# A change to a kernel

A Trainium2 kernel in Tile for eight cores. Each change is traced through the code before it is run; then its result is given, and at the end why.

## The inputs

From the reference program:

~~~python
kernel_name = 'mk_rec_standalone_d1_rec_r8_aebe8f'
_drawn_inputs = setup_float32
def setup_float32(seed: int=0):
    np.random.seed(seed)
    _w = jnp.asarray
    def _rec_inputs():
        import jax
        import jax.numpy as jnp
        _rk = jax.random.key(0)
        r_w_features = jax.random.uniform(jax.random.fold_in(_rk, 1), (1024, 5120), jnp.float32, 0.0, 1)
        r_b_features = jax.random.uniform(jax.random.fold_in(_rk, 2), (1024, 5120), jnp.float32, 0.0, 1)
        r_white_to_move = jax.random.uniform(jax.random.fold_in(_rk, 3), (1024, 1), jnp.float32, 0.0, 0.999707)
        return (r_w_features, r_b_features, r_white_to_move)
    r_w_features, r_b_features, r_white_to_move = _rec_inputs()
    def _L0_rec_setup():
        import jax, jax.numpy as jnp
        import numpy as np
        INPUT_LAYER_SIZE = 5120
        L1, L2, L3 = (256, 32, 32)
        key = jax.random.key(0)
        ks = jax.random.split(key, 12)
        B = 512
        w_features = jax.random.uniform(ks[0], (B, INPUT_LAYER_SIZE), dtype=jnp.float32)
        b_features = jax.random.uniform(ks[1], (B, INPUT_LAYER_SIZE), dtype=jnp.float32)
        white_to_move = jax.random.uniform(ks[2], (B, 1), dtype=jnp.float32)
        s_in = 1.0 / np.sqrt(INPUT_LAYER_SIZE)
        s1 = 1.0 / np.sqrt(2 * L1)
        s2 = 1.0 / np.sqrt(L2)
        s3 = 1.0 / np.sqrt(L3)
        W_in = jax.random.uniform(ks[3], (L1, INPUT_LAYER_SIZE), jnp.float32, -s_in, s_in)
        b_in = jax.random.uniform(ks[4], (L1,), jnp.float32, -s_in, s_in)
        W1 = jax.random.uniform(ks[5], (L2, 2 * L1), jnp.float32, -s1, s1)
        b1 = jax.random.uniform(ks[6], (L2,), jnp.float32, -s1, s1)
        W2 = jax.random.uniform(ks[7], (L3, L2), jnp.float32, -s2, s2)
        b2 = jax.random.uniform(ks[8], (L3,), jnp.float32, -s2, s2)
        W3 = jax.random.uniform(ks[9], (1, L3), jnp.float32, -s3, s3)
        b3 = jax.random.uniform(ks[10], (1,), jnp.float32, -s3, s3)
        return {'w_features': w_features, 'b_features': b_features, 'white_to_move': white_to_move, 'W_in': W_in, 'b_in': b_in, 'W1': W1, 'b1': b1, 'W2': W2, 'b2': b2, 'W3': W3, 'b3': b3}
    _L0_rec_all = _L0_rec_setup()
    _L0_rec_in = {k: v for k, v in _L0_rec_all.items() if k in ('W_in', 'b_in', 'W1', 'b1', 'W2', 'b2', 'W3', 'b3')}
    del _L0_rec_all
    return {'r_w_features': r_w_features, 'r_b_features': r_b_features, 'r_white_to_move': r_white_to_move, 'L0_rec_W_in': _L0_rec_in['W_in'], 'L0_rec_b_in': _L0_rec_in['b_in'], 'L0_rec_W1': _L0_rec_in['W1'], 'L0_rec_b1': _L0_rec_in['b1'], 'L0_rec_W2': _L0_rec_in['W2'], 'L0_rec_b2': _L0_rec_in['b2'], 'L0_rec_W3': _L0_rec_in['W3'], 'L0_rec_b3': _L0_rec_in['b3']}
def setup_float32(seed=0):
    import zlib
    import numpy as np
    out = dict(_drawn_inputs(seed))
    spreads = {}
    factors = {}
    for name, (base, spread) in spreads.items():
        noise = np.random.default_rng([zlib.crc32(name.encode()), seed]).standard_normal(out[name].shape)
        drawn = base * np.exp(spread * noise) if base else spread * noise
        out[name] = jnp.asarray(drawn.astype(out[name].dtype))
    for name, factor in factors.items():
        out[name] = (out[name] * factor).astype(out[name].dtype)
    return out
def setup_inputs():
    return {k: jnp.asarray(v).astype(jnp.bfloat16) for k, v in setup_float32(0).items()}
~~~

## The kernel

This version passes the check below.

~~~python
import concourse.bass as bass
import concourse.tile as tile
from concourse import mybir
from concourse.libnrt import (
    PhysicalAddress,
    get_dma_mask_from_physical,
    logical_to_physical_core_id,
)
from concourse.masks import make_identity
BF = mybir.dt.bfloat16
F32 = mybir.dt.float32
ALU = mybir.AluOpType
AF = mybir.ActivationFunctionType
POOL = mybir.EngineType.Pool
KG = ("core_b", "hbm")
PE = mybir.EngineType.PE
def input_shard_spec():
    return {
        "r_w_features": ("core_a", KG),
        "r_b_features": ("core_a", KG),
        "L0_rec_W_in": (None, KG),
    }
def _peer(arm, rank):
    first = arm.logical - arm.logical % 8
    return logical_to_physical_core_id(first + rank, arm.node_id_4 & 1, trn_type="TRN2")
def _pick(mask, taken, n):
    got = [e for e in range(16) if (mask >> e) & 1 and not (taken >> e) & 1][:n]
    assert len(got) == n
    return sum(1 << e for e in got)
def kernel(tc, ins, outs):
    nc = tc.nc
    feats = (ins["r_w_features"], ins["r_b_features"])
    W = ins["L0_rec_W_in"]
    t = ins["r_white_to_move"]
    out = outs[0]
    NB = 5
    NC = 8
    GROUPS = ((0, 1, 2), (3, 4), (5,), (6,))
    SEM = (0, 1, 2, 2)
    NG = 3
    QR = 16
    GR = [QR * len(cs) for cs in GROUPS]
    with (
        tc.sbuf_pool(name="sb", bufs=1) as sb,
        tc.psum_pool(name="acc", bufs=3) as acc,
        tc.psum_pool(name="ps", bufs=1) as ps,
        tc.manual_schedule(),
    ):
        def load(dst, src, eng=nc.sync):
            eng.dma_start(out=dst, in_=src.rearrange("r (a k) -> a r k", a=4))
        WN = [sb.tile([128, 1280], BF, name="WN0")] + [sb.tile([128, 640], BF, name=f"WN1{i}") for i in range(2)]
        FN = [[sb.tile([128, 640], BF, name=f"FN{c}_{x}") for x in range(2)] for c in range(NC)]
        WT = [sb.tile([128, NB, 128], F32, name=f"WT{h}") for h in range(2)]
        FT = [sb.tile([128, NB, 128], F32, name=f"FT{c}") for c in range(NC)]
        def load_w(h):
            if h == 0:
                load(WN[0][:], W[0:128])
            else:
                load(WN[1][:], W[128:192])
                load(WN[2][:], W[192:256])
        def load_f(c, eng=nc.sync, colours=(0, 1)):
            for x in colours:
                load(FN[c][x][:], feats[x][64 * c : 64 * c + 64], eng)
        load_w(0)
        load_f(0)
        load_w(1)
        load_f(1)
        load_f(2, colours=(0,))
        load_f(3, colours=(0,))
        for c in (4, 7, 5, 6):
            load_f(c)
        zer = sb.tile([128, 512], BF, name="zer")
        nc.vector.memset(zer[:], 0.0)
        ones = sb.tile([1, 256], BF, name="ones")
        nc.vector.memset(ones[:], 1.0)
        dump = sb.tile([1, 256], BF, name="dump")
        nc.scalar.activation(out=dump[:], in_=ones[:], func=AF.Copy)
        def warm(n):
            wps = acc.tile([128, 256], F32, name="pa")
            for i in range(n):
                nc.tensor.matmul(wps[:], zer[:, 0:128], zer[:, 0:256], start=True, stop=True)
        warm(13)
        rvL = [sb.tile([128, 4, 32], BF, name=f"rvL{i}") for i in range(2)]
        fin = sb.tile([1, 2, 512], BF, name="fin")
        hid = sb.tile([128, 4, 80], BF, name="hid")
        h2 = [hid[:, i] for i in range(2)]
        h3 = [hid[:, 2 + i] for i in range(2)]
        W1T = sb.tile([128, 4, 128], BF, name="W1T")
        W23 = sb.tile([128, 2, 128], BF, name="W23")
        W2T, W3T = W23[:, 0], W23[:, 1]
        nc.scalar.activation(out=W1T[:].rearrange("p m o -> p (m o)"), in_=zer[:], func=AF.Copy)
        nc.scalar.activation(out=W23[:].rearrange("p m o -> p (m o)"), in_=zer[:, 0:256], func=AF.Copy)
        nc.vector.memset(hid[:], 0.0)
        nc.vector.memset(hid[32:33], 1.0)
        nil = sb.tile([128, 96], BF, name="nil")
        nc.vector.memset(nil[:], 0.0)
        ident = sb.tile([128, 128], BF, name="ident")
        g = nc.gpsimd
        bin_ = sb.tile([128, 2], BF, name="bin")
        binr = sb.tile([1, 256], BF, name="binr")
        b1c = sb.tile([128, 1], BF, name="b1c")
        tcol = sb.tile([128, 1], BF, name="tcol")
        with nc.allow_non_contiguous_dma(reason="32 biases"):
            g.dma_start(out=binr[:], in_=ins["L0_rec_b_in"][:].unsqueeze(0))
            g.memset(b1c[:], 0.0)
            g.memset(tcol[:], 0.0)
            g.dma_start(out=b1c[0:32, :], in_=ins["L0_rec_b1"][:].unsqueeze(1))
        make_identity(nc, ident[:])
        g.memset(fin[:], 0.0)
        nident = sb.tile([128, 128], BF, name="nident")
        nc.scalar.activation(out=nident[:], in_=ident[:], func=AF.Copy, scale=-1.0)
        hident = sb.tile([128, 128], BF, name="hident")
        nc.scalar.activation(out=hident[:], in_=ident[:], func=AF.Copy, scale=0.5)
        b4 = sb.tile([128, 2], F32, name="b4")
        tN = sb.tile([128, 2], BF, name="tN")
        tNf = sb.tile([128, 2], F32, name="tNf")
        tO = sb.tile([128, 80], F32, name="tO")
        tO2 = sb.tile([128, 32], F32, name="tO2")
        W1N = sb.tile([32, 512], BF, name="W1N")
        late = sb.tile([1, 2], BF, name="late")
        W2N = sb.tile([32, 32], BF, name="W2N")
        rv = [sb.tile([128, 4, 4 * n], BF, name=f"rv{i}") for i, n in enumerate(GR[:2])]
        rvG = sb.tile([128, 2, 4, 4 * QR], BF, name="rvG")
        rv += [rvG[:, n] for n in range(2)]
        load_f(2, g, (1,))
        load_f(3, g, (1,))
        pid = g.partition_id()
        half = (pid // 4) * 512
        tN_row = half + 448
        tq = t[bass.ds(half + (pid % 4) * 16, 7 * 64), :].rearrange("(c r) o -> c r o", r=64)
        with nc.allow_non_contiguous_dma(reason="112 rows"):
            g.dma_start(out=tcol[0:112, :], in_=tq[:, 0:16, :])
        with nc.allow_non_contiguous_dma(reason="64 rows"):
            g.dma_start(
                out=tN[:],
                in_=t[bass.ds(tN_row, 64), :].rearrange("(i u) o -> o i u", u=2).to_broadcast([4, 32, 2]),
            )
        def small_loads():
            nc.sync.dma_start(out=W1N[:], in_=ins["L0_rec_W1"][:, :])
            nc.sync.dma_start(out=W2N[:], in_=ins["L0_rec_W2"][:, :])
            nc.sync.dma_start(out=W2T[32:33, 0:32], in_=ins["L0_rec_b2"][:].unsqueeze(0))
            with nc.allow_non_contiguous_dma(reason="32 weights"):
                nc.sync.dma_start(out=W3T[0:32, 0:1], in_=ins["L0_rec_W3"][:, :].rearrange("o k -> k o"))
            nc.sync.dma_start(out=W3T[32:33, 0:1], in_=ins["L0_rec_b3"][:].unsqueeze(0))
        small_loads()
        def tr_rows(dst, src, n=2):
            nc.vector.transpose(
                out=dst.rearrange("p b (i u) -> p u b i", u=n),
                in_=src.bitcast(F32).rearrange("p (u b j) -> p u b j", u=n, b=NB),
            )
        def tr_w(h):
            if h == 0:
                tr_rows(WT[0][:], WN[0][:], 4)
            else:
                for i in range(2):
                    tr_rows(WT[1][:, :, 64 * i : 64 * i + 64], WN[1 + i][:])
        def tr_f(c, colours=(0, 1)):
            for x in colours:
                tr_rows(FT[c][:, :, 64 * x : 64 * x + 64], FN[c][x][:])
        def bf_view(tile_):
            v = tile_[:].rearrange("p b r -> p (b r)").bitcast(BF)
            return v.rearrange("p (b r e) -> p b e r", b=NB, e=2)
        with tc.collective(
            replica_groups=[list(range(8))],
            shared_outs=[v[:] for v in rv[:2]] + [rvG[:]] + [v[:] for v in rvL] + [fin[:], nil[:]],
            sems=NG + 3,
        ) as cc:
            pa = {}
            fins = (fin[:, :, 0:320], fin[:, :, 320:512])
            def mm(c, h, colours=None):
                if (c, h) not in pa:
                    pa[c, h] = acc.tile([128, 256], F32, name="pa")
                wv, fv = bf_view(WT[h]), bf_view(FT[c])
                for cols in (slice(0, 128),) if colours is None else [slice(64 * x, 64 * x + 64) for x in colours]:
                    for k in range(2 * NB):
                        b, e = divmod(k, 2)
                        nc.tensor.matmul(pa[c, h][:, cols], wv[:, b, e], fv[:, b, e, cols], start=(k == 0), stop=(k == 2 * NB - 1))
            def engines(arm, r, dst, n, taken=0):
                return _pick(get_dma_mask_from_physical(_peer(arm, r), _peer(arm, dst)), taken, n)
            def to(arm, dst, mask, src, ap, sem):
                ph = PhysicalAddress.from_phys(_peer(arm, dst))
                return bass.RemoteDMATransfer(
                    dma_engine_mask=mask, srcs=[src], dsts=[bass.Dst(ap, rid=arm.pa.rid, pnc=ph.pnc, write_sem=sem.sem)]
                )
            def each_core(*sends):
                for arm in tc.SwitchCoreId([POOL], n=512):
                    for send in sends:
                        send(arm, arm.logical % 8)
            def send_group(gi):
                def send(arm, r):
                    A, me = divmod(r, 4)
                    taken, tr = 0, []
                    for d in range(4):
                        m = engines(arm, r, 4 * A + d, 4, taken)
                        taken |= m
                        src = E[gi][:, d].rearrange("p h x i -> p (h x i)")
                        tr.append(to(arm, 4 * A + d, m, src, rv[gi][:, me], cc.sems[SEM[gi]]))
                    cc.remote_dma_fused(tr)
                return send
            def got_groups(*gs):
                cc.wait_inc(cc.sems[SEM[gs[0]]], 16 * len(gs), acquire=[rvG[:] if gi > 1 else rv[gi][:] for gi in gs[:1]])
            def self_signals(*parts):
                def send(arm, r):
                    if r == 0:
                        return
                    me = PhysicalAddress.from_phys(_peer(arm, r)).pnc
                    m = engines(arm, r, r, 16)
                    for k in parts:
                        dst = bass.Dst(
                            nil[:, 16 * k + 16 : 16 * k + 32], rid=arm.pa.rid, pnc=me, write_sem=cc.sems[NG + 2].sem
                        )
                        cc.remote_dma_fused([bass.RemoteDMATransfer(dma_engine_mask=m, srcs=[nil[:, 0:16]], dsts=[dst])])
                return send
            def send_last(i):
                def send(arm, r):
                    A, me = divmod(r, 4)
                    taken, tr = 0, []
                    for d in range(4):
                        m = engines(arm, r, 4 * A + d, 4, taken)
                        taken |= m
                        tr.append(to(arm, 4 * A + d, m, EL[i][:, d], rvL[i][:, me], cc.sems[NG + i]))
                    cc.remote_dma_fused(tr)
                return send
            def got_last(i):
                cc.wait_inc(cc.sems[NG + i], 16, acquire=[rvL[i][:]])
            def send_y(i, y, chunks):
                def send(arm, r):
                    A, me = divmod(r, 4)
                    taken, tr = 0, []
                    for j, c in enumerate(chunks):
                        m = engines(arm, r, 0, 1, taken)
                        taken |= m
                        at = 64 * j + QR * me
                        tr.append(to(arm, 0, m, y[:, QR * j : QR * j + QR], fins[i][:, A, at : at + QR], cc.sems[NG + 2]))
                    cc.remote_dma_fused(tr)
                return send
            def got_y():
                cc.wait_inc(cc.sems[NG + 2], 8 * 8, acquire=[fin[:]])
            E = [sb.tile([128, 4, 2, 2, n], BF, name=f"E{i}") for i, n in enumerate(GR)]
            EL = [sb.tile([128, 4, 32], BF, name=f"EL{i}") for i in range(2)]
            def evac(c, h):
                if c == 7:
                    nc.scalar.activation(
                        out=EL[h][:].rearrange("p q (x i) -> p q x i", x=2),
                        in_=pa[c, h][:, 0:128].rearrange("p (x q i) -> p q x i", x=2, q=4),
                        func=AF.Copy,
                    )
                    return
                gi = [i for i, cs in enumerate(GROUPS) if c in cs][0]
                at = QR * GROUPS[gi].index(c)
                nc.scalar.activation(
                    out=E[gi][:, :, h, :, at : at + QR].rearrange("p q x i -> p x q i"),
                    in_=pa[c, h][:, 0:128].rearrange("p (x q i) -> p x q i", x=2, q=4),
                    func=AF.Identity,
                    bias=b4[:, h : h + 1],
                )
            NM = GR[2] + GR[3]
            NR = [GR[0] + GR[1], NM + QR]
            S0 = sb.tile([128, 4, NR[0]], F32, name="S0")
            S1 = [ps.tile([128, 2, NM], F32, name=f"S1{j}") for j in range(2)]
            S2 = ps.tile([128, 4, QR], F32, name="S2")
            s2 = [sb.tile([128, 2, 4 * GR[i]], F32, name=f"s2{i}") for i in range(2)]
            H1 = {}
            Y = [sb.tile([1, NR[i]], BF, name=f"y{i}") for i in range(2)]
            u0 = sb.tile([128, 2, NR[0]], F32, name="u0")
            d0 = sb.tile([128, 2, NR[0]], F32, name="d0")
            def sum0(i, eng, between=lambda: None):
                o = sum(GR[:i])
                eng.tensor_tensor(s2[i][:], rv[i][:, 0:2], rv[i][:, 2:4], ALU.add)
                between()
                s2v = s2[i][:].rearrange("p s (x i) -> p s x i", x=4)
                eng.tensor_tensor(S0[:, :, o : o + GR[i]], s2v[:, 0], s2v[:, 1], ALU.add)
            def diff0(i, eng):
                o = sum(GR[:i])
                r = slice(o, o + GR[i])
                Sv = S0[:].rearrange("p (h c) r -> p h c r", c=2)
                eng.tensor_tensor(d0[:, :, r], Sv[:, :, 0, r], Sv[:, :, 1, r], ALU.subtract)
            def mix0_scale():
                nc.vector.tensor_tensor(u0[:], d0[:], tO[:].unsqueeze(1).to_broadcast([128, 2, NR[0]]), ALU.mult)
            def reduce1():
                for j, wts in enumerate(((ident, nident), (hident, hident))):
                    o = S1[j][:].rearrange("p h (n i) -> p n h i", n=2)
                    for x in range(2):
                        for s in range(4):
                            v = rvG[:, :, s].rearrange("p n (h x i) -> p n h x i", h=2, x=2)[:, :, :, x]
                            nc.tensor.matmul(o, wts[x][:], v, start=(x == 0 and s == 0), stop=(x == 1 and s == 3))
            def bias2():
                nc.tensor.matmul(
                    S2[:].rearrange("p (x h) i -> p x h i", x=2),
                    ident[:],
                    bin_[:].unsqueeze(1).unsqueeze(3).to_broadcast([128, 2, 2, QR]),
                    start=True,
                    stop=False,
                )
            def reduce2(h):
                o = S2[:].rearrange("p (x h) i -> p h x i", x=2)[:, h]
                for s in range(4):
                    v = rvL[h][:, s].rearrange("p (x i) -> p x i", x=2)
                    nc.tensor.matmul(o, ident[:], v, start=False, stop=(h == 1 and s == 3))
            def clip2():
                nc.vector.tensor_scalar(
                    H1[1][:, :, NM:], S2[:], 0.0, 1.0, ALU.max, ALU.min
                )
            AM = [sb.tile([128, 4, n], BF, name=f"a{i}") for i, n in enumerate((NR[0], NM))]
            for i in range(2):
                H1[i] = sb.tile([128, 4, NR[i]], BF, name=f"h1{i}")
            u1 = sb.tile([128, 2, NM], F32, name="u1")
            def mix0_add():
                Sv = S0[:].rearrange("p (h c) r -> p h c r", c=2)
                nc.vector.tensor_tensor(AM[0][:, 0:2], Sv[:, :, 1], u0[:], ALU.add)
                nc.vector.tensor_tensor(AM[0][:, 2:4], Sv[:, :, 0], u0[:], ALU.subtract)
            def mix1_scale():
                nc.vector.tensor_tensor(u1[:], S1[0][:], tO2[:].unsqueeze(1).to_broadcast([128, 2, NM]), ALU.mult)
            def mix1_add():
                nc.vector.tensor_tensor(AM[1][:, 0:2], S1[1][:], u1[:], ALU.add)
                nc.vector.tensor_tensor(AM[1][:, 2:4], S1[1][:], u1[:], ALU.subtract)
            def clip1(i):
                nc.vector.tensor_scalar(H1[i][:, :, 0 : (NR[0], NM)[i]], AM[i][:], 0.0, 1.0, ALU.max, ALU.min)
            def l1_bias(i):
                nc.tensor.matmul(
                    PL[i][0][:, 0 : NR[i]], ident[:], b1c[:].to_broadcast([128, NR[i]]), start=True, stop=False
                )
            def l1(i):
                for m in range(4):
                    nc.tensor.matmul(PL[i][0][:, 0 : NR[i]], W1T[:, m], H1[i][:, m], start=False, stop=(m == 3))
            def clip(i, layer):
                n = NR[i]
                dst = (h2, h3)[layer - 1][i][0:32, 0:n]
                nc.vector.tensor_scalar(dst, PL[i][layer - 1][0:32, 0:n], 0.0, 1.0, ALU.max, ALU.min)
            def l2(i):
                nc.tensor.matmul(PL[i][1][:, 0 : NR[i]], W2T, h2[i][:, 0 : NR[i]], start=True, stop=True)
            def l3(i):
                nc.tensor.matmul(PL[i][2][:, 0 : NR[i]], W3T, h3[i][:, 0 : NR[i]], start=True, stop=True)
            def ycopy(i):
                src = PL[i][2][0:1, 0 : NR[i]]
                nc.scalar.activation(out=Y[i][:], in_=src, func=AF.Copy)
            def spread_t():
                wp = acc.tile([128, 256], F32, name="pa")[:, 0:112]
                nc.tensor.matmul(wp, tcol[:].to_broadcast([128, 128]), ident[:, 0:112], start=True, stop=True)
                nc.scalar.activation(out=tO[:], in_=wp[:, 0:80], func=AF.Copy)
                nc.scalar.activation(out=tO2[:], in_=wp[:, 80:112], func=AF.Copy, bias=-0.5)
            def small_transposes():
                wp = acc.tile([128, 256], F32, name="pa")[:, 0:128]
                for m in range(4):
                    nc.tensor.matmul(
                        wp[:, 32 * m : 32 * m + 32], W1N[:, 128 * m : 128 * m + 128], ident[0:32, 0:32], start=True, stop=True
                    )
                nc.scalar.activation(out=W1T[:, :, 0:32], in_=wp.rearrange("p (m o) -> p m o", m=4), func=AF.Copy)
            def add7(x):
                nc.vector.tensor_tensor(X7[x][:], FN[7][1 - x][:], p7[:], (ALU.add, ALU.subtract)[x])
            def tr7(x):
                tr_rows(FT[7][:, :, 64 * x : 64 * x + 64], X7[x][:])
            def scale7(u):
                k = slice(320 * u, 320 * u + 320)
                nc.scalar.activation(out=p7[:, k], in_=d7[:, k], func=AF.Copy, scale=tNf[:, u : u + 1])
            def bias_columns():
                wp = acc.tile([128, 256], F32, name="pa")[:, 0:2]
                for h in range(2):
                    nc.tensor.matmul(
                        wp[:, h : h + 1], binr[:, 128 * h : 128 * h + 128], ones[:, 0:1], start=True, stop=True
                    )
                nc.scalar.activation(out=bin_[:], in_=wp, func=AF.Copy)
                nc.scalar.activation(out=b4[:], in_=wp, func=AF.Copy, scale=0.25)
            d7 = sb.tile([128, 640], BF, name="d7")
            p7 = sb.tile([128, 640], BF, name="p7")
            X7 = [sb.tile([128, 640], BF, name=f"X7{x}") for x in range(2)]
            PLL = [ps.tile([128, 512], F32, name=f"PL{i}") for i in range(2)]
            PL = [[p[:, 128 * j : 128 * j + 128] for j in range(3)] for p in PLL]
            def chunk(c):
                for h in range(2):
                    mm(c, h)
                    evac(c, h)
            def by_colour(c):
                for x in range(2):
                    for h in range(2):
                        mm(c, h, (x,))
                for h in range(2):
                    evac(c, h)
            bias_columns()
            warm(4)
            for i in range(2):
                l1_bias(i)
            bias2()
            warm(2)
            tr_w(0)
            tr_f(0)
            tr_w(1)
            mm(0, 0, (0, 1))
            evac(0, 0)
            mm(0, 1)
            evac(0, 1)
            tr_f(1)
            by_colour(1)
            tr_f(2, (1, 0))
            each_core(self_signals(0, 1, 2))
            mm(2, 0, (1, 0))
            evac(2, 0)
            mm(2, 1)
            evac(2, 1)
            tr_f(3, (1, 0))
            nc.scalar.activation(out=tNf[:], in_=tN[:], func=AF.Copy)
            spread_t()
            chunk(3)
            tr_f(4)
            nc.vector.tensor_tensor(d7[:], FN[7][0][:], FN[7][1][:], ALU.subtract)
            tr_f(5)
            for h in range(2):
                mm(4, h)
                scale7(h)
                evac(4, h)
            nc.gpsimd.tensor_copy(late[:], FN[5][0][0:1, 0:2])
            each_core(send_group(0), send_group(1))
            got_groups(0)
            sum0(0, nc.gpsimd)
            diff0(0, nc.gpsimd)
            by_colour(5)
            tr_f(6, (0,))
            add7(0)
            tr_f(6, (1,))
            add7(1)
            tr7(0)
            tr7(1)
            by_colour(6)
            mm(7, 0, (0, 1))
            evac(7, 0)
            mm(7, 1)
            evac(7, 1)
            each_core(self_signals(3), send_group(2), send_group(3), send_last(0), send_last(1))
            small_transposes()
            got_groups(1)
            sum0(1, nc.vector, lambda: nc.vector.transpose(out=W2T[0:32, 0:32], in_=W2N[:]))
            diff0(1, nc.vector)
            mix0_scale()
            mix0_add()
            got_groups(2, 3)
            got_last(0)
            got_last(1)
            reduce1()
            mix1_scale()
            clip1(0)
            mix1_add()
            reduce2(0)
            reduce2(1)
            l1(0)
            clip2()
            clip1(1)
            l1(1)
            clip(0, 1)
            l2(0)
            clip(1, 1)
            l2(1)
            clip(0, 2)
            l3(0)
            ycopy(0)
            clip(1, 2)
            l3(1)
            ycopy(1)
            each_core(send_y(0, Y[0], GROUPS[0] + GROUPS[1]), send_y(1, Y[1], GROUPS[2] + GROUPS[3] + (7,)))
            got_y()
        nc.sync.dma_start(out=out[:, :].rearrange("(a r) o -> o a r", a=2), in_=fin[:])
~~~

## The check

Each version is built for the chip and then run in the instruction-level simulator with its race detector on. The run must end, and the outputs must be finite and agree with the reference within bounds. A version can fail by a data race, a semaphore race, a deadlock, NaN or inf, wrong values, a read of memory that it has not written, or a refusal by the build. The simulator fills memory that was never written with NaN and refuses most reads of bytes that still belong to an earlier tile. Tile gives a tile its slot at its first write; tiles of one tag take their slots in the order in which the code first writes them, while other ready work may be reordered; a deadlock over slots is found when the kernel is built.

## Change 1, to the kernel above

~~~diff
--- before.py
+++ after.py
@@ -85,10 +85,12 @@
         hid = sb.tile([128, 4, 80], BF, name="hid")
         h2 = [hid[:, i] for i in range(2)]
         h3 = [hid[:, 2 + i] for i in range(2)]
+        W1N = sb.tile([128, 512], BF, name="W1N")
         W1T = sb.tile([128, 4, 128], BF, name="W1T")
         W23 = sb.tile([128, 2, 128], BF, name="W23")
         W2T, W3T = W23[:, 0], W23[:, 1]
         nc.scalar.activation(out=W1T[:].rearrange("p m o -> p (m o)"), in_=zer[:], func=AF.Copy)
+        nc.scalar.activation(out=W1N[:], in_=zer[:], func=AF.Copy)
         nc.scalar.activation(out=W23[:].rearrange("p m o -> p (m o)"), in_=zer[:, 0:256], func=AF.Copy)
         nc.vector.memset(hid[:], 0.0)
         nc.vector.memset(hid[32:33], 1.0)
@@ -116,7 +118,6 @@
         tNf = sb.tile([128, 2], F32, name="tNf")
         tO = sb.tile([128, 80], F32, name="tO")
         tO2 = sb.tile([128, 32], F32, name="tO2")
-        W1N = sb.tile([32, 512], BF, name="W1N")
         late = sb.tile([1, 2], BF, name="late")
         W2N = sb.tile([32, 32], BF, name="W2N")
         rv = [sb.tile([128, 4, 4 * n], BF, name=f"rv{i}") for i, n in enumerate(GR[:2])]
@@ -136,7 +137,7 @@
                 in_=t[bass.ds(tN_row, 64), :].rearrange("(i u) o -> o i u", u=2).to_broadcast([4, 32, 2]),
             )
         def small_loads():
-            nc.sync.dma_start(out=W1N[:], in_=ins["L0_rec_W1"][:, :])
+            nc.sync.dma_start(out=W1N[0:32], in_=ins["L0_rec_W1"][:, :])
             nc.sync.dma_start(out=W2N[:], in_=ins["L0_rec_W2"][:, :])
             nc.sync.dma_start(out=W2T[32:33, 0:32], in_=ins["L0_rec_b2"][:].unsqueeze(0))
             with nc.allow_non_contiguous_dma(reason="32 weights"):
@@ -238,11 +239,11 @@
                 cc.wait_inc(cc.sems[NG + 2], 8 * 8, acquire=[fin[:]])
             E = [sb.tile([128, 4, 2, 2, n], BF, name=f"E{i}") for i, n in enumerate(GR)]
             EL = [sb.tile([128, 4, 32], BF, name=f"EL{i}") for i in range(2)]
-            def evac(c, h):
+            def evac(c, h, colours=slice(0, 2)):
                 if c == 7:
                     nc.scalar.activation(
-                        out=EL[h][:].rearrange("p q (x i) -> p q x i", x=2),
-                        in_=pa[c, h][:, 0:128].rearrange("p (x q i) -> p q x i", x=2, q=4),
+                        out=EL[h][:].rearrange("p q (x i) -> p q x i", x=2)[:, :, colours],
+                        in_=pa[c, h][:, 0:128].rearrange("p (x q i) -> p q x i", x=2, q=4)[:, :, colours],
                         func=AF.Copy,
                     )
                     return
@@ -270,11 +271,9 @@
                 between()
                 s2v = s2[i][:].rearrange("p s (x i) -> p s x i", x=4)
                 eng.tensor_tensor(S0[:, :, o : o + GR[i]], s2v[:, 0], s2v[:, 1], ALU.add)
-            def diff0(i, eng):
-                o = sum(GR[:i])
-                r = slice(o, o + GR[i])
+            def diff0():
                 Sv = S0[:].rearrange("p (h c) r -> p h c r", c=2)
-                eng.tensor_tensor(d0[:, :, r], Sv[:, :, 0, r], Sv[:, :, 1, r], ALU.subtract)
+                nc.vector.tensor_tensor(d0[:], Sv[:, :, 0], Sv[:, :, 1], ALU.subtract)
             def mix0_scale():
                 nc.vector.tensor_tensor(u0[:], d0[:], tO[:].unsqueeze(1).to_broadcast([128, 2, NR[0]]), ALU.mult)
             def reduce1():
@@ -305,10 +304,9 @@
             for i in range(2):
                 H1[i] = sb.tile([128, 4, NR[i]], BF, name=f"h1{i}")
             u1 = sb.tile([128, 2, NM], F32, name="u1")
-            def mix0_add():
+            def mix0_add(x):
                 Sv = S0[:].rearrange("p (h c) r -> p h c r", c=2)
-                nc.vector.tensor_tensor(AM[0][:, 0:2], Sv[:, :, 1], u0[:], ALU.add)
-                nc.vector.tensor_tensor(AM[0][:, 2:4], Sv[:, :, 0], u0[:], ALU.subtract)
+                nc.vector.tensor_tensor(AM[0][:, 2 * x : 2 * x + 2], Sv[:, :, 1 - x], u0[:], (ALU.add, ALU.subtract)[x])
             def mix1_scale():
                 nc.vector.tensor_tensor(u1[:], S1[0][:], tO2[:].unsqueeze(1).to_broadcast([128, 2, NM]), ALU.mult)
             def mix1_add():
@@ -343,7 +341,7 @@
                 wp = acc.tile([128, 256], F32, name="pa")[:, 0:128]
                 for m in range(4):
                     nc.tensor.matmul(
-                        wp[:, 32 * m : 32 * m + 32], W1N[:, 128 * m : 128 * m + 128], ident[0:32, 0:32], start=True, stop=True
+                        wp[:, 32 * m : 32 * m + 32], W1N[:, 128 * m : 128 * m + 128], ident[:, 0:32], start=True, stop=True
                     )
                 nc.scalar.activation(out=W1T[:, :, 0:32], in_=wp.rearrange("p (m o) -> p m o", m=4), func=AF.Copy)
             def add7(x):
@@ -409,11 +407,10 @@
                 scale7(h)
                 evac(4, h)
             nc.gpsimd.tensor_copy(late[:], FN[5][0][0:1, 0:2])
-            each_core(send_group(0), send_group(1))
+            by_colour(5)
+            each_core(send_group(0), send_group(1), send_group(2))
             got_groups(0)
             sum0(0, nc.gpsimd)
-            diff0(0, nc.gpsimd)
-            by_colour(5)
             tr_f(6, (0,))
             add7(0)
             tr_f(6, (1,))
@@ -423,27 +420,29 @@
             by_colour(6)
             mm(7, 0, (0, 1))
             evac(7, 0)
-            mm(7, 1)
-            evac(7, 1)
-            each_core(self_signals(3), send_group(2), send_group(3), send_last(0), send_last(1))
+            for x in range(2):
+                mm(7, 1, (x,))
+                evac(7, 1, slice(x, x + 1))
+            each_core(self_signals(3), send_group(3), send_last(0), send_last(1))
             small_transposes()
             got_groups(1)
             sum0(1, nc.vector, lambda: nc.vector.transpose(out=W2T[0:32, 0:32], in_=W2N[:]))
-            diff0(1, nc.vector)
+            diff0()
             mix0_scale()
-            mix0_add()
             got_groups(2, 3)
             got_last(0)
             got_last(1)
             reduce1()
+            mix0_add(0)
             mix1_scale()
-            clip1(0)
+            mix0_add(1)
             mix1_add()
             reduce2(0)
             reduce2(1)
             l1(0)
+            clip1(0)
+            clip1(1)
             clip2()
-            clip1(1)
             l1(1)
             clip(0, 1)
             l2(0)
~~~

### Trace

1. The hunks in order.
- Hunk 1: `W1N` becomes [128, 512] bf16, allocated earlier and zero-filled by a ScalarE copy of `zer`.
- Hunk 2: the old [32, 512] `W1N` goes.
- Hunk 3: the load of W1 targets `W1N[0:32]`.
- Hunk 4: `evac` gains `colours`, used in the `c == 7` branch on `EL[h]` and `pa[c, h]`.
- Hunk 5: `diff0` becomes one VectorE instruction over all of `d0`.
- Hunk 6: `mix0_add(x)` issues one half of `AM[0]`.
- Hunk 7: `small_transposes` uses `ident[:, 0:32]`, a contraction over 128 partitions.
- Hunk 8: `by_colour(5)` precedes the sends, `send_group(2)` joins groups 0 and 1, and the GpSimd `diff0(0, ...)` goes.
- Hunk 9: chunk 7, half 1 is done by colour. `send_group(2)` leaves the last send. `diff0()` takes the place of `diff0(1, nc.vector)`, and the `mix0_add` calls move. `clip1(0)` moves from before `mix1_add()` to after `l1(0)`, and `clip1(1)` moves before `clip2()`.

2. W1N. Who writes partitions 32 to 127 before the matmul reads them? `nc.scalar.activation(out=W1N[:], in_=zer[:], func=AF.Copy)` writes all 128 partitions by 512 columns; `zer` is [128, 512], so the shapes match. The DMA then overwrites `W1N[0:32]`, a write after a write that Tile tracks. Per-partition bytes stay 1024, since a 32-partition tile reserves the same bytes on all partitions. No space question arises.

3. `small_transposes`. For m = 0, lhsT is `W1N[:, 0:128]` (K = 128, M = 128) and rhs is `ident[:, 0:32]` (K = 128, N = 32). Output column o is the sum over p of W1N[p, :] times ident[p, o], which is W1N[o, :]. Rows 32 to 127 are zero on both sides for o below 32. m = 3 takes columns 384 to 511. Output columns 96 to 127 of `wp` are the last. The values are unchanged.

4. `evac(7, 1, slice(x, x + 1))`. For x = 0, out is [128, 4, 1, 16] of `EL[1]`, and in is the permuted `pa[7, 1]` columns 0 to 63, also [128, 4, 1, 16]. For x = 1, columns 64 to 127. Is `pa[7, 1]` reallocated for the second colour? `if (c, h) not in pa` keeps the first tile. Does the second colour's `start=(k == 0)` spoil the first? The Trainium skill's PSUM page says that `first_mm` clears bits over the bank, not data, and the first colour's group has already stopped. Can ScalarE read the bank while TensorE writes it? Both accesses are to one tensor and one bank, and Tile serializes that pair of engines. `evac(7, 0)` uses the default `slice(0, 2)`, the whole half. Both halves of `EL[1]` are written before `send_last(1)`.

5. Group 2 sent earlier. `GROUPS[2] = (5,)`, and `by_colour(5)` ends with both `evac(5, h)`, which fill `E[2]`. Its send now follows those writes in the code. Do counts shift? `SEM = (0, 1, 2, 2)`: groups 2 and 3 both use `cc.sems[2]`, and `got_groups(2, 3)` waits for 16 * 2 = 32. Each group is still sent once, so four senders times four engines give 16 per group, 32 in total. The wait asks for the full sum, so no intermediate value can satisfy it early. Closed.

6. Could the move hold something in a cycle? The sends of groups 0 and 1 now stand in one switch with group 2, so they may leave after chunk 5. Chunk 5 needs `tr_f(5)` and three rotating `pa` slots, each freed by a ScalarE evacuation. None of these waits for received data, because `got_groups(0)` comes later in the code. No cycle appears. `late` still reads `FN[5]`, loaded long before.

7. `diff0`. `S0` is [128, 4, 80]; `sum0(0, nc.gpsimd)` writes columns 0 to 47 and `sum0(1, nc.vector, ...)` writes 48 to 79. `diff0()` follows both, so all 80 columns are written. Its output `d0` is [128, 2, 80], and `Sv[:, :, 0]` is [128, 2, 80]. Operands are fp32 in SBUF on VectorE, legal. GpSimd's write reaches VectorE through a dependency that Tile makes a semaphore for.

8. `mix0_add`. x = 0 gives `AM[0][:, 0:2]` = Sv[:, :, 1] + u0; x = 1 gives `AM[0][:, 2:4]` = Sv[:, :, 0] - u0. These are the old formulas, and both calls precede `clip1(0)`. `mix1_scale` between them touches `u1` only.

9. The tail order. The new lines read `reduce2(1)`, `l1(0)`, `clip1(0)`, `clip1(1)`, `clip2()`, `l1(1)`. Who writes `H1[0]` before `l1(0)`? `l1(0)` runs `nc.tensor.matmul(PL[i][0][:, 0 : NR[i]], W1T[:, m], H1[i][:, m], ...)` for m = 0 to 3, reading `H1[0][:, 0]` through `H1[0][:, 3]`, 80 columns each. `H1[0]` is created by `sb.tile([128, 4, NR[i]], BF, name=f"h1{i}")`, with no memset. A search for writers: `clip1(0)` writes `H1[0][:, :, 0:80]`; `clip2` writes `H1[1]` only; `clip1(1)` writes `H1[1][:, :, 0:48]`. No other line writes `H1[0]`.

10. Could the dependency tracking put `clip1(0)` ahead of `l1(0)`? Tile records dependencies from the access history in the traced order. When `l1(0)` is traced, `H1[0]` has no writer, so no read-after-write edge exists. When `clip1(0)` is traced afterwards, it becomes a write after a read, which holds it behind `l1(0)`. The order is therefore enforced the wrong way round on every schedule. The tile's first write comes only after `l1(0)`, so the four matmuls read a tile that holds nothing yet. This is a read of memory never written; if the simulator let it through, the bytes would be NaN.

11. The second batch, briefly. `clip1(1)` writes columns 0 to 47 of `H1[1]` and `clip2()` columns 48 to 63; they are disjoint and both precede `l1(1)`. `AM[1]` is complete after `mix1_add()`. Nothing fails there.

12. Weighing. The W1N padding, the colour split, the regrouped send and the merged `diff0` all close. The one fault is `l1(0)` before `clip1(0)`: the matmul's moving operand `H1[0]` has no earlier writer, and this holds on every schedule. The forecast is a failure as a read of unwritten memory, with NaN as the less likely label.

Verdict before the run: it reads memory that it has not written, or goes out of bounds (chance of passing: 2 in 100).

### Result

The version read memory that it had not written, or went out of bounds.

~~~text
concourse.bass_interp.WorkerFailure: Worker process crashed during simulation: 1 (exit code 1), 2 (exit code 1), 3 (exit code 1)
Worker 1 raised RuntimeError: Attempt to read data for sbuf tensor h10_245 (id: 78) accessed memory that's uninitialized
(The other workers' errors are in this exception's `raised`, and on stderr.)
~~~

## Trying a fix

Step 9 found this fault: the message's `h10_245` is the tile named by `f"h1{i}"` at i = 0, `H1[0]`, which `l1(0)` reads before `clip1(0)` writes it. Exchanging those two lines keeps the clip after `mix1_add()`, as the change intended.

~~~diff
--- before.py
+++ after.py
@@ -440,6 +440,6 @@
             reduce2(0)
             reduce2(1)
+            clip1(0)
             l1(0)
-            clip1(0)
             clip1(1)
             clip2()
~~~

`clip1(0)` now writes all four blocks of 80 columns of `H1[0]` before `l1(0)` reads them, after both `mix0_add` calls filled `AM[0]`. No count or tile size changes. For `H1[1]`, `clip1(1)` and `clip2()` cover 48 and 16 columns before `l1(1)`. The remaining risk is a fault hidden behind the first, in the earlier group 2 send or the split evacuation of chunk 7; the sums there agree, so a pass is likely. Chance of passing: 91 in 100.

The patched version passed the check.

The run confirms that the exchange cures the fault and that the rest passes with it; the patched version was not run on a chip, and no hunk was tested alone. It adds no needless order and gives up only the faulty placement. `clip1(0)` could also stand between `mix0_add(1)` and `mix1_add()`. The forecast's "cover 48 and 16 columns" is false: `clip1(1)` covers 32, `clip2()` 16.

## Why change 1 failed

The deciding rule is that in straight-line Tile code the write of a matmul's moving operand must stand in the code before its read; the code and the run's message show that it was broken. Before the change, `clip1(0)` stood before `mix1_add()` and so before `l1(0)`, which gave the matmuls a write to wait for. A chip would be harmed too: by the code the matmuls would take bytes that `clip1(0)` had not yet produced (not run).

The trace in hindsight. Steps 9 and 10 decided it, and their account of the order of `l1(0)` and `clip1(0)` holds.

Step 9 is false in "`clip1(1)` writes `H1[1][:, :, 0:48]`": `NM = GR[2] + GR[3]` is 16 + 16 = 32, so it writes columns 0 to 31. Step 11 is false in "columns 0 to 47 of `H1[1]` and `clip2()` columns 48 to 63": they are 0 to 31 and 32 to 47, since `NR[1]` is 48. Both are still disjoint and complete before `l1(1)`, so the outcome stands.

Step 6 is false in "three rotating `pa` slots": three is the size of the pool, and `by_colour(5)` makes two tiles, one for each half. Step 8's "touches `u1` only" holds for writes alone: `mix1_scale` also reads `S1[0]` and `tO2`, which changes nothing here.

The patched version keeps the padded `W1N`, the early `send_group(2)`, the split `evac` and the merged `diff0()`, so the check accepts them together.

To carry over. When a clip or other producer is moved among the calls of a tail, find the reader of its tile and confirm that the producer still comes before it in the code, since Tile orders accesses as the code records them.
